# A change to a kernel

A Trainium2 kernel in raw Bass. Each change is traced through the code before it is run; then its result is given, and at the end why.

## The inputs

From the reference program:

~~~python
kernel_name = 'mk_seq_postln_d1_jaxref_r8_0e9e3f'
~~~

The reference program's inputs, by name, type and shape:

~~~text
L0_attn_x: float32 [4, 1024, 256]
L0_attn_Wq: float32 [256, 2048]
L0_attn_Wk: float32 [256, 512]
L0_attn_Wv: float32 [256, 512]
L0_attn_Wo: float32 [2048, 256]
L0_ffn_gate_w: float32 [8, 256]
L0_ffn_w_up: float32 [704, 256]
L0_ffn_w_gate: float32 [704, 256]
L0_ffn_w_down: float32 [256, 704]
L0_ffn_up_A: float32 [8, 16, 256]
L0_ffn_up_B: float32 [8, 704, 16]
L0_ffn_gate_A: float32 [8, 16, 256]
L0_ffn_gate_B: float32 [8, 704, 16]
L0_ffn_down_A: float32 [8, 16, 704]
L0_ffn_down_B: float32 [8, 256, 16]
~~~

## The kernel

This version passes the check below. Parts that the changes do not touch are left out, as marked.

~~~python
from contextlib import ExitStack
from types import SimpleNamespace
import concourse.bass as bass
from concourse import mybir
F32 = mybir.dt.float32
F32R = mybir.dt.float32r
BF16 = mybir.dt.bfloat16
ALU = mybir.AluOpType
ACT = mybir.ActivationFunctionType
AX = mybir.AxisListType
P = 128
D = 256
DC = D // P
B, T = 4, 1024
HEADS, KV, HD, WIN = 16, 4, 128, 64
GT2 = 512
TT2 = GT2 // P
REP = HEADS // KV
GT = 256
GW = GT // WIN
NG = B * T // GT
GPB = T // GT
TT = GT // P
NT = B * T // P
E, R, HID = 8, 16, 704
HC = -(-HID // P)
# ... lines 27 to 30 left out
ER = E * R
FFN_SHAPES = [(DC, HID), (DC, HID), (DC, ER), (DC, ER), (1, HID), (1, HID), (HC, ER), (1, D), (HC, D)]
# ... lines 33 to 36 left out
BIG = 3e38
EPS = 1e-5
HI, LO = 0, 1
# ... lines 40 to 50 left out
def product(eng, out, stationary, moving, chunks, start=True, stop=True):
    last = None
    n = len(chunks) * len(PARTS)
    for k, c in enumerate(chunks):
        for j, (a, b) in enumerate(PARTS):
            m = k * len(PARTS) + j
# ... lines 57 to 62 stand in the diff
    raw_up, raw_gt, raw_up_a, raw_gt_a, raw_up_b, raw_gt_b, raw_down_a, raw_down_b, raw_down = w.raw
    at = [0]
# ... lines 65 to 74 left out
    w.gate = parts(DC, WHOLE)
    w.down = parts(HC, D)
    w.up_a, w.gate_a = parts(DC, ER), parts(DC, ER)
# ... lines 78 to 95 stand in the diff
    top, mask_tok = keep.top, keep.mask_tok
# ... lines 97 to 104 stand in the diff
        n_q, n_k = 2 * DC * HEADS * HD, 2 * DC * KV * HD
        wq_sb, wk_sb, wv_sb = (split_area[:, a:b].rearrange("p (a c n) -> p a c n", a=2, c=DC)
# ... lines 107 to 115 left out
        neg_s = local("neg_s", [P, 2 * GW, P])
        neg_max = local("neg_max", [P, 2 * GW])
        row_sum = local("row_sum", [P, 2 * GW])
# ... lines 119 to 125 stand in the diff
        mean_var = local("mean_var", [P, TT, 2])
# ... lines 127 to 133 stand in the diff
        mask_table = local("mask_table", [P, NG, WIN])
        logits = local("logits", [P, NT * E])
        same = local("same", [P, NT, E])
# ... lines 137 to 150 stand in the diff
        w_hi, w_lo = sem("w_hi"), sem("w_lo")
        ident_ready, masks_ready, filled = sem("ident_ready"), sem("masks_ready"), sem("filled")
# ... lines 153 to 155 left out
        q_done, q_copied = sem("q_done"), sem("q_copied")
# ... lines 157 to 159 left out
        s_done, max_done, exp_done = sem("s_done"), sem("max_done"), sem("exp_done")
        inv_done, prob_ready = sem("inv_done"), sem("prob_ready")
        pt_done, pt_hi, pt_lo = sem("pt_done"), sem("pt_hi"), sem("pt_lo")
        o_done, o_hi, o_lo = sem("o_done"), sem("o_hi"), sem("o_lo")
        wo_done, y_read = sem("wo_done"), sem("y_read")
        stats_done, mean_done, var_ready, rstd_ready, x1_ready = (
            sem("stats_done"), sem("mean_done"), sem("var_ready"), sem("rstd_ready"), sem("x1_ready"))
        x1t_done, x1t_copied, logit_done, logit_copied = (
# ... lines 168 to 174 stand in the diff
        with nc.Block() as block:
            @block.sync
            def _(sp_):
                def load_x(i):
                    need(sp_, xt_done, i)
                    sp_.dma_start(x_in[:, :, :], x_tiles[i]).then_inc(x_loaded, 16)
                def load_res(i):
                    need(sp_, y_read, i)
                    sp_.dma_start(x_res[:, :, :], x_tiles[i]).then_inc(res_loaded, 16)
                def store_x1(i):
                    sp_.wait_ge(x1_ready, i + 1)
                    sp_.dma_start(x1_tiles[i], x1_cur[:, :, :]).then_inc(x1_stored, 16)
                load_x(0)
                sp_.dma_start(raw_wk, wk.rearrange("(c p) n -> p c n", p=P)).then_inc(wk_loaded, 16)
# ... lines 189 to 194 left out
                sp_.dma_start(gate_sb[:, :, :], gate_wt.rearrange("(c p) n -> p c n", p=P)).then_inc(gate_loaded, 16)
                load_x(1)
                for g in range(KV):
                    sp_.wait_ge(w_lo, AT_WQ[g])
                    sp_.dma_start(raw_wo[g], wo_rows[:, g * REP:(g + 1) * REP, :]).then_inc(wo_loaded[g], 16)
                load_x(2)
                load_res(0)
                sp_.wait_ge(w_lo, AT_WO[-1])
                for out, src in ffn_loads:
                    sp_.dma_start(out, src).then_inc(ffn_loaded, 16)
# ... lines 205 to 208 left out
                for i in (NG - 2, NG - 1):
                    load_res(i)
                    store_x1(i - 1)
# ... lines 212 to 219 stand in the diff
                def then_wait(instruction, count):
                    instruction.then_inc(filled, 1)
                    pool.wait_ge(filled, count)
                then_wait(pool.memset(ident[:, :], 0.0), 1)
# ... lines 224 to 246 left out
                first = mask_table[:, :, :].rearrange("p (b g) k -> p b g k", b=B)[:, :, 0, :]
# ... lines 248 to 251 left out
                pool.memset(v_sb[WIN:P, 0, :, :].bitcast(F32), 0.0).then_inc(carry_zero, 1)
                pool.wait_ge(carry_zero, 2)
                pool.memset(minus_half[:, :], -0.5).then_inc(half_ready, 1)
                pool.wait_ge(half_ready, 1)
                for e in range(E):
                    pool.memset(order[:, e:e + 1], float(E - e)).then_inc(order_ready, 1)
                    pool.wait_ge(order_ready, e + 1)
                pool.memset(keep.ones[:, :], 1.0).then_inc(consts_ready, 1)
                pool.wait_ge(consts_ready, 1)
                pool.tensor_copy(keep.ident_bf[:, :], ident[:, :]).then_inc(consts_ready, 1)
# ... lines 262 to 265 left out
                def rstd_of(i):
                    pool.wait_ge(var_ready, i + 1)
# ... lines 268 to 275 stand in the diff
                    pe.wait_ge(x_loaded, 16 * (i + 1))
# ... lines 277 to 323 left out
                def scores(i, g):
                    s = 4 * i + g
                    for b in range(2):
# ... lines 327 to 332 left out
                        for t in range(4):
                            w, pair = 2 * b + t // 2, t % 2
# ... lines 335 to 385 left out
                def group(i, first, last):
                    for g in range(KV):
                        transpose_prob(i, g)
                        if not (last and g == 3):
                            scores(i + (g + 1) // KV, (g + 1) % KV)
                        if not (last and g >= 2):
                            project_q(i + (g + 2) // KV, (g + 2) % KV)
                        head_out(i, g)
                        if g == 1 and not last:
                            transpose_x(i + 1)
                        if g == 2:
                            if not last:
                                project_k(i + 1)
                                pe.wait_ge(xt_lo, i + 2)
                            if not first:
                                transpose_x1(i - 1)
                        if g == 3:
                            if not last:
                                project_v(i + 1)
                            if not first:
                                gate_logits(i - 1)
                        if not (first and g == 0):
                            project_out(i - (g == 0), (g - 1) % KV)
# ... lines 409 to 415 left out
                group(0, True, False)
                pe.wait_ge(gate_loaded, 16)
# ... lines 418 to 424 stand in the diff
            @block.scalar
# ... lines 426 to 431 stand in the diff
                        act.wait_ge(pt_done, 2 * s + b + 1)
                        need(act, o_done, 2 * s + b - 1)
                        act.activation(pt_sb[:, HI, 2 * b:2 * b + 2, :].rearrange("p w n -> p (w n)"),
                                       po[b][:, :], ACT.Copy).then_inc(pt_hi, 1)
                def exps(i, g, b):
                    s = 4 * i + g
                    act.wait_ge(max_done, 2 * s + b + 1)
                    need(act, pt_done, 2 * s + b - 1)
                    for t in range(4):
                        n, w = 4 * b + t, 2 * b + t // 2
                        out, src = prob[:, n, :], neg_s[:, n, :]
                        if w % 2 == 0:
                            out = out.rearrange("p (a k) -> p a k", a=2)[:, ::-1, :]
                            src = src.rearrange("p (a k) -> p a k", a=2)
# ... lines 446 to 482 left out
                def group(i, first, last):
                    for g in range(KV):
# ... lines 485 to 502 left out
                        if last:
                            if g == 0:
                                act.wait_ge(ffn_loaded, 16 * len(ffn_loads))
                                act.wait_ge(k_done, 2 * NG)
# ... lines 507 to 514 stand in the diff
                def split_q(g):
# ... lines 516 to 518 left out
                act.wait_ge(wk_loaded, 16)
# ... lines 520 to 522 left out
                act.wait_ge(wv_loaded, 16)
# ... lines 524 to 534 left out
                group(0, True, False)
# ... lines 536 to 541 stand in the diff
                def lo_part(out, src, hi):
                    return dve.tensor_tensor(out, src, hi.bitcast(F32), ALU.subtract)
                def stand(n):
                    dve.memset(spare[:, n:n + 1], 0.0)
                def prob_lo(i, g):
                    s = 4 * i + g
                    for b in range(2):
                        dve.wait_ge(pt_hi, 2 * s + b + 1)
                        lo_part(pt_sb[:, LO, 2 * b:2 * b + 2, :].rearrange("p w n -> p (w n)"), po[b][:, :],
                                pt_sb[:, HI, 2 * b:2 * b + 2, :].rearrange("p w n -> p (w n)")).then_inc(pt_lo, 1)
# ... lines 552 to 566 left out
                def normalise(i, g):
                    s = 4 * i + g
                    for b in range(2):
# ... lines 570 to 572 left out
                        tiles = prob[:, 4 * b:4 * b + 4, :]
# ... lines 574 to 632 left out
                def group(i, first, last):
                    for g in range(KV):
# ... lines 635 to 654 left out
                        if g == 3:
                            if not last:
# ... lines 657 to 669 stand in the diff
                step, splits_seen = [0], [0]
                def routed(instruction):
# ... lines 672 to 678 stand in the diff
                        return per_tile.unsqueeze(2).to_broadcast([P, count, E])
# ... lines 680 to 697 stand in the diff
                def split_q(g):
                    cols = slice(g * REP * HD, (g + 1) * REP * HD)
# ... lines 700 to 708 left out
                v_lo_of(0)
# ... lines 710 to 732 stand in the diff
        [product_z, c_rows, gated, mixed_sb] = carve(raw, [(4, GT2), (4, GT2), (2, GT2), (1, GT2)])
# ... lines 734 to 740 stand in the diff
        mask_delta = local("mask_delta", [P, GT2])
        parts = local("parts", [P, 2, 3, 2, GT2], F32R)
# ... lines 743 to 750 left out
        mask_wide = local("mask_wide", [P, 2, TT2, ER], BF16)
# ... lines 752 to 754 left out
        diag = local("diag", [2 * B, 2 * B])
# ... lines 756 to 775 stand in the diff
        part_hi, part_lo, down_done = sem("part_hi"), sem("part_lo"), sem("down_done")
# ... lines 777 to 812 left out
        with nc.Block() as block:
            @block.sync
            def _(sp_):
                def load_x1(n):
                    need(sp_, x1t_done, n)
                    sp_.dma_start(x1_in[:, :, :], x1_tiles[n]).then_inc(x1_loaded, 16)
                def load_res(n):
                    need(sp_, out_read, n)
                    sp_.dma_start(x1_res[:, :, :], x1_tiles[n]).then_inc(res_loaded, 16)
# ... lines 822 to 827 stand in the diff
                    load_x1(n + 1)
# ... lines 829 to 833 left out
                sp_.wait_ge(out_stored, 16 * NG2)
            @block.gpsimd
            def _(pool):
                def widen_masks(n):
                    need(pool, mask_done, n)
                    for k in range(2):
                        src = mask_tok[:, k, :, :].rearrange("p t e -> p (t e)")[:, bass.ds(n * (TT2 * E), TT2 * E)]
                        pool.tensor_copy(mask_wide[:, k, :, :].rearrange("p t (e r) -> p (t e) r", r=R),
                                         src.unsqueeze(2).to_broadcast([P, TT2 * E, R])).then_inc(mask_wide_ready, 1)
# ... lines 843 to 850 left out
                def rstd_of(n):
                    pool.wait_ge(var_ready, n + 1)
                    need(pool, norm_done, n)
                    pool.tensor_tensor(rstd[:, :], var_eps[:, :], minus_half[:, :], ALU.pow).then_inc(rstd_ready, 1)
# ... lines 855 to 859 left out
                def z_delta_lo(n, p):
                    pool.wait_ge(z_hi, 4 * n + 2)
                    pool.tensor_tensor(z_delta[:, p, 0, LO, :], product_z[:, 1, :], z_delta[:, p, 0, HI, :].bitcast(F32),
                                       ALU.subtract).then_inc(z_up_delta_lo, 1)
                def sum_y(n):
                    pool.wait_ge(y_read, 2 * n + 2)
                    pool.tensor_tensor(y_masked[:, 0, :], y_masked[:, 0, :], y_masked[:, 1, :], ALU.add).then_inc(y_summed, 1)
                def group(n, p):
                    first = isinstance(n, int) and n == 0
                    last = isinstance(n, int) and n == NG2 - 1
                    if not first:
                        sum_y(n - 1)
                    if not last:
                        second_mask(n + 1, 1 - p)
                    if not first:
                        rstd_of(n - 1)
                    if not (isinstance(n, int) and n >= NG2 - 2):
                        widen_masks(n + 2)
# ... lines 878 to 884 stand in the diff
                widen_masks(1)
# ... lines 886 to 888 left out
                rstd_of(NG2 - 1)
            @block.tensor
# ... lines 891 to 907 stand in the diff
                        for t in range(TT2):
                            last = pe.transpose(banks[k][:, t * P:(t + 1) * P], c_wide[:, k, t, :], ident[:, :])
                    last.then_inc(c_done, 1)
                def low_rank_in(n, p, k):
# ... lines 912 to 918 stand in the diff
                    slot = {1: c_copied, 2: mask_copied, 3: x1t_lo}.get(j)
                    if slot:
                        pe.wait_ge(slot, 2 * n + 2 if n_is_last(n) else 2 * n + 4)
# ... lines 922 to 935 stand in the diff
                                       lambda a, c: z_first[:, p, k, a, :], (0,), start=False)
# ... lines 937 to 958 left out
                def down(n, j):
                    u = HC * n + j
                    if j == 0:
# ... lines 962 to 967 stand in the diff
                                            lambda a, rows: parts[rows, j % 2, 2, a, t * P:(t + 1) * P],
                                            lambda a, rows: down_sb[rows, a, j, :], j, weights_first=False,
# ... lines 970 to 978 left out
                def group(n, p):
                    first = isinstance(n, int) and n == 0
                    last = n_is_last(n)
# ... lines 982 to 987 stand in the diff
                            if j == 0:
                                turn_weights(n + 1, pair[1])
                            elif j == 1:
                                turn_masks(n + 1)
                            elif j == 2:
                                turn_x1(n + 1)
                            elif j >= HC - 2:
                                low_rank_in(n + 1, 1 - p, j - (HC - 2))
                        if j > 0 or not first:
                            before = (n, j - 1) if j > 0 else (n - 1, HC - 1)
                            down_low_rank(*before)
                            if j == 1:
                                if not first:
                                    fold(n - 1)
                                delta(n, p, j)
# ... lines 1003 to 1020 stand in the diff
                fold(NG2 - 1)
            @block.scalar
            def _(act):
# ... lines 1024 to 1037 stand in the diff
                        act.activation(c_rows[:, 2 * p + k, :], banks[k][:, :], ACT.Copy).then_inc(c_copied, 1)
                def z_hi_of(n, p, which, k):
                    act.wait_ge(z_masked, 4 * n + 2 * k + which + 1)
                    act.activation((z_first, z_delta)[which][:, p, k, HI, :], product_z[:, 2 * k + which, :], ACT.Copy).then_inc(z_hi, 1)
# ... lines 1042 to 1051 left out
                def part_hi_of(n, j, k):
# ... lines 1053 to 1059 left out
                    act.activation(parts[rows, j % 2, k, HI, :], gated[rows, k, :] if k < 2 else mixed_sb[rows, 0, :],
                                   ACT.Copy).then_inc(part_hi, 1)
                def y_hi_of(n):
                    act.wait_ge(y_summed, n + 1)
                    need(act, fold_done, n)
                    act.activation(y_parts[:, HI, :], y_masked[:, 0, :], ACT.Copy).then_inc(y_hi, 1)
                def group(n, p):
                    first = isinstance(n, int) and n == 0
# ... lines 1068 to 1073 stand in the diff
                            elif j == 1:
                                copy_masks(n + 1, 1 - p)
                            elif j == 2:
                                turned_hi(n + 1, 1 - p)
                        part_hi_of(n, j, 0)
                        if j >= HC - 2 and not last:
                            z_hi_of(n + 1, 1 - p, 0, j - (HC - 2))
                        silu(n, j, 1)
                        part_hi_of(n, j, 1)
                        part_hi_of(n, j, 2)
                        if j == HC - 2 and not last:
                            z_hi_of(n + 1, 1 - p, 1, 0)
                        if j == 0 and not first:
# ... lines 1087 to 1100 stand in the diff
            def _(dve):
                def lo_part(out_, src, hi):
                    return dve.tensor_tensor(out_, src, hi.bitcast(F32), ALU.subtract)
# ... lines 1104 to 1110 stand in the diff
                        need(dve, z_gate_delta_lo, n)
                        need(dve, z_up_delta_lo, n)
                    for which in range(2):
                        m = mask_rows[:, p, 0, :] if which == 0 else mask_delta[:, :]
                        dve.tensor_tensor(product_z[:, 2 * k + which, :], z_bank[k][:, :], m, ALU.mult).then_inc(z_masked, 1)
                def z_lo_of(n, p, which, k):
                    dve.wait_ge(z_hi, 4 * n + 2 * k + which + 1)
                    both = (z_first, z_delta)[which][:, p, k, :, :]
                    done = z_gate_delta_lo if which == 1 else z_lo
                    lo_part(both[:, LO, :], product_z[:, 2 * k + which, :], both[:, HI, :]).then_inc(done, 1)
                def gate(n, j, k):
# ... lines 1122 to 1124 left out
                    dve.tensor_tensor(gated[rows, k, :], gated[rows, k, :], sums(j)[1], ALU.mult).then_inc(gate_done, 1)
# ... lines 1126 to 1180 left out
                def group(n, p):
                    first = isinstance(n, int) and n == 0
# ... lines 1183 to 1211 left out
                def softmax_step(instruction):
                    step[0] += 1
                    instruction.then_inc(soft, 1)
                    dve.wait_ge(soft, step[0])
                by_seq = top[:, :, :].rearrange("p k (b t) -> p (k b) t", t=TPB)
                softmax_step(dve.tensor_reduce(tile_max[:, :], by_seq, AX.X, ALU.max))
# ... lines 1218 to 1239 stand in the diff
                add_out(NG2 - 1)
                norm_stats(NG2 - 1)
                norm_apply(NG2 - 1)
def build(nc, x, wq, wk, wv, wo, gate_wt, w_up, w_gate, w_down, up_a, up_b, gate_a, gate_b, down_a, down_b, out):
    x1_dram = nc.dram_tensor("x1_dram", [B * T, D], F32, kind="Internal").ap()
    with ExitStack() as ctx:
        def sem(name):
            return ctx.enter_context(nc.semaphore(name))
        def sbuf(name, shape, dt=F32):
# ... lines 1249 to 1258 stand in the diff
        def by_rows(w):
# ... lines 1260 to 1268 left out
        attention_phase(nc, sem, raw, split_area, experts, x, wq, wk, wv, wo, gate_wt, ffn_loads, x1_dram, keep)
        expert_phase(nc, sem, raw, experts, x1_dram, out, keep)
# ... lines 1271 to 1294 left out
~~~

## The check

Each version is built for the chip and then run in the instruction-level simulator with its race detector on. The run must end, and the outputs must be finite and agree with the reference within bounds. A version can fail by a data race, a semaphore race, a deadlock, NaN or inf, wrong values, a read of memory that it has not written, or a refusal by the build. The simulator fills memory that was never written with NaN and refuses most reads of bytes that still belong to an earlier tile.

## Change 1, to the kernel above

~~~diff
--- before.py
+++ after.py
@@ -57,6 +57,19 @@
             last = eng.matmul(out, stationary(a, c), moving(b, c), start=start and m == 0,
                               stop=stop and m == n - 1, skip_group_check=True)
     return last
+def turn_tiles(pe, banks, tokens, ident):
+    last = None
+    for c in range(DC):
+        for t in range(TT2):
+            last = pe.transpose(banks[c][:, t * P:(t + 1) * P], tokens[:, t, c * P:(c + 1) * P], ident[:, :])
+    return last
+def turn_mask_tiles(pe, banks, mask_wide, ident_bf):
+    last = None
+    for k in range(2):
+        for t in range(TT2):
+            last = pe.matmul(banks[k][:, t * P:(t + 1) * P], mask_wide[:, k, t, :], ident_bf[:, :],
+                             start=True, stop=True)
+    return last
 def expert_weights(raw, split_area, up_b, gate_b):
     w = SimpleNamespace()
     w.raw = carve(raw, FFN_SHAPES)
@@ -78,18 +91,21 @@
     w.down_a = parts(HC, ER)
     w.down_b = parts(D)
     w.up_b, w.gate_b = up_b, gate_b
+    start = sum(a * b for a, b in FFN_SHAPES[0:2])
+    w.first_mask_wide = raw[:, start:start + 2 * DC * ER].bitcast(BF16).rearrange("p (k t n) -> p k t n", k=2, t=TT2)
     whole, last_gate, last_up = slice(0, WHOLE), slice(WHOLE, WHOLE + HLAST), slice(WHOLE + HLAST, HPAD)
     tail = slice(WHOLE, HID)
     w.pads = [up_b[:, :, last_gate], gate_b[:, :, last_up]]
     w.splits = [
         [(lambda a: w.up_a[:, a, :, :], raw_up_a), (lambda a: w.gate_a[:, a, :, :], raw_gt_a),
-         (lambda a: w.up_b[:, a, whole], raw_up_b[:, 0, whole])],
-        [(lambda a: w.up_b[:, a, last_up], raw_up_b[:, 0, tail]), (lambda a: w.gate_b[:, a, 0:HID], raw_gt_b[:, 0, :]),
-         (lambda a: w.down_a[:, a, :, :], raw_down_a), (lambda a: w.down_b[:, a, :], raw_down_b[:, 0, :])],
+         (lambda a: w.up_b[:, a, whole], raw_up_b[:, 0, whole]), (lambda a: w.up_b[:, a, last_up], raw_up_b[:, 0, tail])],
+        [(lambda a: w.gate_b[:, a, 0:HID], raw_gt_b[:, 0, :]), (lambda a: w.down_a[:, a, :, :], raw_down_a),
+         (lambda a: w.down_b[:, a, :], raw_down_b[:, 0, :])],
         [(lambda a: w.up[:, a, :, whole], raw_up[:, :, whole]), (lambda a: w.up[:, a, :, last_up], raw_up[:, :, tail]),
          (lambda a: w.up[:, a, :, last_gate], raw_gt[:, :, tail])],
-        [(lambda a: w.gate[:, a, :, :], raw_gt[:, :, whole]), (lambda a: w.down[:, a, :, :], raw_down)],
+        [(lambda a: w.gate[:, a, :, :], raw_gt[:, :, whole])],
     ]
+    w.raw_down = raw_down
     return w
 def attention_phase(nc, sem, raw, split_area, experts, x, wq, wk, wv, wo, gate_wt, ffn_loads, x1_dram, keep):
     ident, ffn_loaded = keep.ident, keep.ffn_loaded
@@ -97,8 +113,6 @@
     with ExitStack() as ctx:
         def local(name, shape, dt=F32):
             return ctx.enter_context(nc.sbuf_tensor("attn_" + name, shape, dt))
-        def bank(name):
-            return ctx.enter_context(nc.psum_tensor("attn_" + name, [P, 512], F32))
         raw_wq = [carve(raw[:, g * RQ:], [(DC, REP * HD)])[0] for g in range(KV)]
         raw_wo = [carve(raw[:, g * RQ:], [(REP, D)])[0] for g in range(KV)]
         raw_wk, raw_wv = carve(raw[:, KV * RQ:], [(DC, KV * HD), (DC, KV * HD)])
@@ -119,7 +133,8 @@
         spare = local("spare", [P, 2 * KV + 1])
         row_inv = local("row_inv", [P, 2 * GW])
         prob = local("prob", [P, 2 * GW, P])
-        pt_sb = local("pt_sb", [P, 2, GW, REP * WIN], F32R)
+        pt_sb = keep.turned[:, :, :].rearrange("p a (w n) -> p a w n", w=GW)
+        x1t_first = keep.turned[:, :, :].rearrange("p a (c n) -> p a c n", c=DC)
         o_sb = local("o_sb", [P, 2, 2, TT, REP, P], F32R)
         summed = local("summed", [P, TT, D])
         stats = local("stats", [P, TT, 6])
@@ -127,7 +142,7 @@
         var_eps = local("var_eps", [P, TT])
         minus_half = keep.minus_half
         rstd = local("rstd", [P, TT])
-        x1_cur = local("x1_cur", [P, TT, D])
+        x1_cur = keep.x1_cur
         x1t = local("x1t", [P, DC, GT])
         mask = local("mask", [P, P])
         mask_first = local("mask_first", [P, P])
@@ -137,14 +152,14 @@
         order = local("order", [P, E])
         chosen = local("chosen", [P, 2, NT, E])
         key = local("key", [P, NT])
-        qp = [bank("qp0"), bank("qp1")]
-        sp = [bank("sp0"), bank("sp1")]
-        po = [bank("po0"), bank("po1")]
-        yp = bank("yp")
-        mp = bank("mp")
+        qp = keep.banks[0:2]
+        sp = keep.banks[2:4]
+        po = keep.banks[4:6]
+        yp = keep.banks[6]
+        mp = keep.banks[7]
         x_loaded, res_loaded = sem("x_loaded"), sem("res_loaded")
-        wk_loaded, wv_loaded, gate_loaded, x1_stored = (
-            sem("wk_loaded"), sem("wv_loaded"), sem("gate_loaded"), sem("x1_stored"))
+        wk_loaded, wv_loaded, gate_loaded = sem("wk_loaded"), sem("wv_loaded"), sem("gate_loaded")
+        x1_stored = keep.x1_stored
         wq_loaded = [sem(f"wq_loaded{g}") for g in range(KV)]
         wo_loaded = [sem(f"wo_loaded{g}") for g in range(KV)]
         AT_WK, AT_WQ, AT_WV, AT_WO = 1, (2, 4, 5, 6), 3, (7, 8, 9, 10)
@@ -168,7 +183,8 @@
             sem("x1t_done"), sem("x1t_copied"), sem("logit_done"), sem("logit_copied"))
         mask_set = sem("mask_set")
         order_ready, consts_ready = sem("order_ready"), sem("consts_ready")
-        route = sem("route")
+        route, ROUTED_EARLY = sem("route"), 13
+        EARLY = (NG - 3) * TT
         e_hi, e_lo = sem("e_hi"), sem("e_lo")
         x_tiles = x.rearrange("(n t p) d -> n p t d", t=TT, p=P)
         x1_tiles = x1_dram.rearrange("(n t p) d -> n p t d", t=TT, p=P)
@@ -212,8 +228,6 @@
                 sp_.dma_start(keep.x1_in[:, :, :], x1_dram.rearrange("(n t p) d -> n p t d", t=TT2, p=P)[0])\
                     .then_inc(keep.x1_loaded, 16)
                 store_x1(NG - 1)
-                sp_.wait_ge(x1_stored, 16 * NG)
-                sp_.wait_ge(keep.x1_loaded, 16)
                 sp_.wait_ge(ffn_loaded, 16 * len(ffn_loads))
             @block.gpsimd
             def _(pool):
@@ -268,8 +282,15 @@
                     need(pool, x1_ready, i)
                     pool.tensor_tensor(rstd[:, :], var_eps[:, :], minus_half[:, 0:TT], ALU.pow).then_inc(rstd_ready, 1)
                 rstd_of(0)
-                with pool.Fori(1, NG) as i:
+                with pool.Fori(1, NG - 1) as i:
                     rstd_of(i)
+                pool.wait_ge(route, ROUTED_EARLY)
+                pool.wait_ge(e_lo, 2)
+                for k in range(2):
+                    src = mask_tok[:, k, 0:TT2, :].rearrange("p t e -> p (t e)")
+                    pool.tensor_copy(experts.first_mask_wide[:, k, :, :].rearrange("p t (e r) -> p (t e) r", r=R),
+                                     src.unsqueeze(2).to_broadcast([P, TT2 * E, R])).then_inc(keep.mask_wide_ready, 1)
+                rstd_of(NG - 1)
             @block.tensor
             def _(pe):
                 def transpose_x(i):
@@ -418,7 +439,18 @@
                 with pe.Fori(1, NG - 1) as i:
                     group(i, False, False)
                 group(NG - 1, False, True)
+                pe.wait_ge(keep.x1_loaded, 16)
+                pe.wait_ge(q_copied, 8 * NG)
+                turn_tiles(pe, qp, keep.x1_in, ident).then_inc(keep.x1t_done, 1)
                 project_out(NG - 1, KV - 1)
+                pe.wait_ge(keep.x1t_lo, 2)
+                pe.wait_ge(e_lo, 2)
+                pe.wait_ge(max_done, 8 * NG)
+                for bank, w in ((qp[1], experts.up_a), (sp[1], experts.gate_a)):
+                    product(pe, bank[:, :], lambda a, c: w[:, a, c, :],
+                            lambda a, c: x1t_first[:, a, c, :], range(DC)).then_inc(keep.z_done, 1)
+                pe.wait_ge(keep.mask_wide_ready, 2)
+                turn_mask_tiles(pe, (qp[0], po[1]), experts.first_mask_wide, keep.ident_bf).then_inc(keep.mask_done, 1)
                 pe.wait_ge(logit_copied, NG - 1)
                 transpose_x1(NG - 1)
                 gate_logits(NG - 1)
@@ -426,6 +458,9 @@
             def _(act):
                 def split_hi(out, raw):
                     act.activation(out, raw, ACT.Copy).then_inc(w_hi, 1)
+                def split_experts(g):
+                    for out, src in experts.splits[g]:
+                        act.activation(out(HI), src, ACT.Copy).then_inc(e_hi, 1)
                 def prob_hi(i, g):
                     s = 4 * i + g
                     for b in range(2):
@@ -507,8 +542,8 @@
                                 act.wait_ge(v_done, 2 * NG)
                             if g == 2:
                                 act.wait_ge(q_done, 8 * NG)
-                            for out, src in experts.splits[g]:
-                                act.activation(out(HI), src, ACT.Copy).then_inc(e_hi, 1)
+                            if g < KV - 1:
+                                split_experts(g)
                         if first:
                             act.wait_ge(wo_loaded[g], 16)
                             split_hi(wo_sb[:, HI, g * REP:(g + 1) * REP, :], raw_wo[g])
@@ -536,6 +571,11 @@
                 with act.Fori(1, NG - 1) as i:
                     group(i, False, False)
                 group(NG - 1, False, True)
+                act.wait_ge(o_done, 8 * NG)
+                act.wait_ge(keep.x1t_done, 1)
+                for c in range(DC):
+                    act.activation(x1t_first[:, HI, c, :], qp[c][:, :], ACT.Copy).then_inc(keep.x1t_hi, 1)
+                split_experts(KV - 1)
                 copy_x1t(NG - 1)
             @block.vector
             def _(dve):
@@ -657,13 +697,10 @@
                                 v_lo_of(i + 1)
                             if not first:
                                 copy_logits(i - 1)
-                        if last:
-                            if g == 0:
-                                select(0, (NG - 2) * TT)
-                            for out, src in experts.splits[g]:
-                                splits_seen[0] += 1
-                                dve.wait_ge(e_hi, splits_seen[0])
-                                lo_part(out(LO), src, out(HI)).then_inc(e_lo, 1)
+                        if isinstance(i, int) and i == NG - 2 and g in (0, 2):
+                            select(g // 2, 0, EARLY)
+                        if last and g < KV - 1:
+                            split_experts(g)
                         if first:
                             heads = slice(g * REP, (g + 1) * REP)
                             split_lo(wo_sb[:, LO, heads, :], raw_wo[g], wo_sb[:, HI, heads, :], AT_WO[g])
@@ -672,7 +709,7 @@
                     step[0] += 1
                     instruction.then_inc(route, 1)
                     dve.wait_ge(route, step[0])
-                def select(first_tile, end_tile):
+                def select(k, first_tile, end_tile):
                     tiles = slice(first_tile, end_tile)
                     count = end_tile - first_tile
                     def wide(per_tile):
@@ -680,18 +717,23 @@
                     every = logits[:, :].rearrange("p (t e) -> p t e", e=E)[:, tiles, :]
                     orders = order[:, :].unsqueeze(1).to_broadcast([P, count, E])
                     eq = same[:, tiles, :]
-                    for k in range(2):
-                        if k == 1:
-                            routed(dve.scalar_tensor_tensor(out=every, in0=chosen[:, 0, tiles, :], scalar=-BIG, in1=every,
-                                                            op0=ALU.mult, op1=ALU.add))
-                        routed(dve.tensor_reduce(top[:, k, tiles], every, AX.X, ALU.max))
-                        routed(dve.tensor_tensor(eq, every, wide(top[:, k, tiles]), ALU.is_equal))
-                        routed(dve.tensor_tensor(eq, eq, orders, ALU.mult))
-                        routed(dve.tensor_reduce(key[:, tiles], eq, AX.X, ALU.max))
-                        routed(dve.tensor_tensor(chosen[:, k, tiles, :], eq, wide(key[:, tiles]), ALU.is_equal))
-                    dve.tensor_scalar(mask_tok[:, 0, tiles, :], chosen[:, 0, tiles, :], 2.0, None, ALU.mult)
-                    routed(dve.tensor_tensor(eq, chosen[:, 1, tiles, :], chosen[:, 0, tiles, :], ALU.subtract))
-                    routed(dve.tensor_scalar(mask_tok[:, 1, tiles, :], eq, 2.0, None, ALU.mult))
+                    if k == 1:
+                        routed(dve.scalar_tensor_tensor(out=every, in0=chosen[:, 0, tiles, :], scalar=-BIG, in1=every,
+                                                        op0=ALU.mult, op1=ALU.add))
+                    routed(dve.tensor_reduce(top[:, k, tiles], every, AX.X, ALU.max))
+                    routed(dve.tensor_tensor(eq, every, wide(top[:, k, tiles]), ALU.is_equal))
+                    routed(dve.tensor_tensor(eq, eq, orders, ALU.mult))
+                    routed(dve.tensor_reduce(key[:, tiles], eq, AX.X, ALU.max))
+                    routed(dve.tensor_tensor(chosen[:, k, tiles, :], eq, wide(key[:, tiles]), ALU.is_equal))
+                    if k == 1:
+                        dve.tensor_scalar(mask_tok[:, 0, tiles, :], chosen[:, 0, tiles, :], 2.0, None, ALU.mult)
+                        routed(dve.tensor_tensor(eq, chosen[:, 1, tiles, :], chosen[:, 0, tiles, :], ALU.subtract))
+                        routed(dve.tensor_scalar(mask_tok[:, 1, tiles, :], eq, 2.0, None, ALU.mult))
+                def split_experts(g):
+                    for out, src in experts.splits[g]:
+                        splits_seen[0] += 1
+                        dve.wait_ge(e_hi, splits_seen[0])
+                        lo_part(out(LO), src, out(HI)).then_inc(e_lo, 1)
                 def split_lo(out, raw, hi, n):
                     dve.wait_ge(w_hi, n)
                     lo_part(out, raw, hi).then_inc(w_lo, 1)
@@ -710,23 +752,27 @@
                 split_q(2)
                 split_q(3)
                 group(0, True, False)
-                with dve.Fori(1, NG - 1) as i:
+                with dve.Fori(1, NG - 2) as i:
                     group(i, False, False)
                 dve.wait_ge(order_ready, E)
+                group(NG - 2, False, False)
                 group(NG - 1, False, True)
+                for c in range(DC):
+                    dve.wait_ge(keep.x1t_hi, c + 1)
+                    lo_part(x1t_first[:, LO, c, :], qp[c][:, :], x1t_first[:, HI, c, :]).then_inc(keep.x1t_lo, 1)
                 norm_stats(NG - 1)
                 norm_apply(NG - 1)
+                split_experts(KV - 1)
                 copy_logits(NG - 1)
                 dve.wait_ge(logit_copied, NG)
-                select((NG - 2) * TT, NT)
+                select(0, EARLY, NT)
+                select(1, EARLY, NT)
 def expert_phase(nc, sem, raw, experts, x1_dram, out, keep):
     NG2 = B * T // GT2
     TPB = T // P
     with ExitStack() as ctx:
         def local(name, shape, dt=F32):
             return ctx.enter_context(nc.sbuf_tensor("ffn_" + name, shape, dt))
-        def bank(name):
-            return ctx.enter_context(nc.psum_tensor("ffn_" + name, [P, 512], F32))
         up_sb, gt_sb, down_sb = experts.up, experts.gate, experts.down
         up_a_sb, gt_a_sb, down_a_sb = experts.up_a, experts.gate_a, experts.down_a
         up_b_sb, gt_b_sb, down_b_sb = experts.up_b, experts.gate_b, experts.down_b
@@ -734,7 +780,7 @@
         ident, x1_in, x1_loaded, top, mask_tok = keep.ident, keep.x1_in, keep.x1_loaded, keep.top, keep.mask_tok
         minus_half, ident_bf, ones = keep.minus_half, keep.ident_bf, keep.ones
         x1_res = local("x1_res", [P, TT2, D])
-        x1t = local("x1t", [P, 2, 2, DC, GT2], F32R)
+        x1t = [keep.turned[:, :, :].rearrange("p a (c n) -> p a c n", c=DC), local("x1t", [P, 2, DC, GT2], F32R)]
         z_first = local("z_first", [P, 2, 2, 2, GT2], F32R)
         z_delta = local("z_delta", [P, 2, 2, 2, GT2], F32R)
         mask_rows = local("mask_rows", [P, 2, 2, GT2])
@@ -756,20 +802,24 @@
         tile_sum = local("tile_sum", [P, 2 * B])
         seq_inv = local("seq_inv", [P, 2 * B])
         weight = local("weight", [P, 2, NT])
-        pair = [(bank("u0"), bank("g0")), (bank("u1"), bank("g1"))]
+        banks = keep.banks
+        pair = [(banks[2], banks[3]), (banks[0], banks[1])]
         z_bank = [pair[1][1], pair[0][1]]
-        yb = [bank("y0"), bank("y1")]
-        ob = [bank("out0"), bank("out1")]
+        yb = banks[4:6]
+        ob = banks[6:8]
         res_loaded, out_stored = sem("res_loaded2"), sem("out_stored")
+        down_hi, down_lo = sem("down_hi"), sem("down_lo")
         soft = sem("soft")
         max_turned, max_spread, exp_done, sum_spread = (
             sem("max_turned"), sem("max_spread"), sem("exp_done2"), sem("sum_spread"))
         weight_ready = sem("weight_ready")
-        mask_wide_ready, c_wide_ready = sem("mask_wide_ready"), sem("c_wide_ready")
-        x1t_done, x1t_hi, x1t_lo = sem("x1t_done2"), sem("x1t_hi"), sem("x1t_lo")
-        mask_done, mask_copied, second_ready = sem("mask_done"), sem("mask_copied"), sem("second_ready")
+        mask_wide_ready, c_wide_ready = keep.mask_wide_ready, sem("c_wide_ready")
+        x1t_done, x1t_hi, x1t_lo = keep.x1t_done, keep.x1t_hi, keep.x1t_lo
+        mask_done = keep.mask_done
+        mask_copied, second_ready = sem("mask_copied"), sem("second_ready")
         c_done, c_copied = sem("c_done"), sem("c_copied")
-        z_done, z_masked, z_hi, z_lo = sem("z_done"), sem("z_masked"), sem("z_hi"), sem("z_lo")
+        z_done = keep.z_done
+        z_masked, z_hi, z_lo = sem("z_masked"), sem("z_hi"), sem("z_lo")
         z_up_delta_lo, z_gate_delta_lo = sem("z_up_delta_lo"), sem("z_gate_delta_lo")
         base_done, delta_done, silu_done = sem("base_done"), sem("delta_done"), sem("silu_done")
         gate_done, scale_done, mix_done = sem("gate_done"), sem("scale_done"), sem("mix_done")
@@ -822,6 +872,7 @@
                 def store(n):
                     sp_.wait_ge(norm_done, n + 1)
                     sp_.dma_start(out_tiles[n], summed[:, :, :]).then_inc(out_stored, 16)
+                sp_.wait_ge(keep.x1_stored, 16 * NG)
                 load_x1(1)
                 load_res(0)
                 with sp_.Fori(1, NG2 - 1) as n:
@@ -878,7 +929,6 @@
                         widen_weights(n + 2)
                     if not last:
                         z_delta_lo(n + 1, 1 - p)
-                widen_masks(0)
                 widen_weights(0)
                 z_delta_lo(0, 0)
                 widen_weights(1)
@@ -891,17 +941,10 @@
             def _(pe):
                 def turn_x1(n):
                     pe.wait_ge(x1_loaded, 16 * (n + 1))
-                    for c in range(DC):
-                        for t in range(TT2):
-                            last = pe.transpose(pair[1][c][:, t * P:(t + 1) * P], x1_in[:, t, c * P:(c + 1) * P], ident[:, :])
-                    last.then_inc(x1t_done, 1)
+                    turn_tiles(pe, pair[1], x1_in, ident).then_inc(x1t_done, 1)
                 def turn_masks(n):
                     pe.wait_ge(mask_wide_ready, 2 * n + 2)
-                    for k in range(2):
-                        for t in range(TT2):
-                            last = pe.matmul(pair[0][k][:, t * P:(t + 1) * P], mask_wide[:, k, t, :], ident_bf[:, :],
-                                             start=True, stop=True)
-                    last.then_inc(mask_done, 1)
+                    turn_mask_tiles(pe, pair[0], mask_wide, ident_bf).then_inc(mask_done, 1)
                 def turn_weights(n, banks):
                     pe.wait_ge(c_wide_ready, 2 * n + 2)
                     for k in range(2):
@@ -912,7 +955,7 @@
                     pe.wait_ge(x1t_lo, 2 * n + 2)
                     w = (up_a_sb, gt_a_sb)[k]
                     product(pe, z_bank[k][:, :], lambda a, c: w[:, a, c, :],
-                            lambda a, c: x1t[:, p, a, c, :], range(DC)).then_inc(z_done, 1)
+                            lambda a, c: x1t[p][:, a, c, :], range(DC)).then_inc(z_done, 1)
                 def base(n, p, j):
                     u = HC * n + j
                     need(pe, gate_done, 2 * u - 2)
@@ -922,14 +965,14 @@
                     cols = slice(j * P, (j + 1) * P)
                     if j == HC - 1:
                         product(pe, pair[j % 2][0][:, :], lambda a, c: up_sb[:, a, c, cols],
-                                lambda a, c: x1t[:, p, a, c, :], range(DC), stop=False)
+                                lambda a, c: x1t[p][:, a, c, :], range(DC), stop=False)
                     for k, (w, wb) in enumerate(((up_sb, up_b_sb), (gt_sb, gt_b_sb))):
                         bank_ = pair[j % 2][0 if j == HC - 1 else k]
                         if j == 0 and k == 1:
                             pe.wait_ge(z_masked, 4 * n + 4)
                         if j < HC - 1:
                             product(pe, bank_[:, :], lambda a, c: w[:, a, c, cols],
-                                    lambda a, c: x1t[:, p, a, c, :], range(DC), stop=False)
+                                    lambda a, c: x1t[p][:, a, c, :], range(DC), stop=False)
                         if j == 0:
                             pe.wait_ge(z_lo, 2 * n + k + 1)
                         last = product(pe, bank_[:, :], lambda a, c: wb[:, a, cols],
@@ -962,6 +1005,8 @@
                         need(pe, out_read, n)
                         if isinstance(n, int) and n == 0:
                             pe.wait_ge(c_copied, 2)
+                        if isinstance(n, int) and n == 0:
+                            pe.wait_ge(down_lo, 1)
                     pe.wait_ge(part_lo, 3 * u + 3)
                     for t in range(TT2):
                         last = down_product(pe, ob[t // 2][:, (t % 2) * D:(t % 2 + 1) * D],
@@ -982,6 +1027,8 @@
                     for j in range(HC):
                         u = HC * n + j
                         base(n, p, j)
+                        if j == 0 and first:
+                            turn_weights(0, ob)
                         if not last:
                             if j != 3:
                                 need(pe, gate_done, 2 * u)
@@ -1003,18 +1050,12 @@
                             down(*before)
                         if j != 1:
                             delta(n, p, j)
-                turn_x1(0)
                 pe.wait_ge(soft, 1)
                 pe.transpose(ob[0][0:2 * B, 0:P], tile_max[:, :], ident[:, :]).then_inc(max_turned, 1)
                 pe.wait_ge(soft, 3)
                 pe.matmul(ob[0][:, 128:128 + 2 * B], ones[0:2 * B, :], diag[:, :], start=True, stop=True).then_inc(max_spread, 1)
-                turn_masks(0)
-                low_rank_in(0, 0, 0)
                 pe.wait_ge(soft, 5)
                 pe.matmul(ob[1][:, 0:2 * B], ones[:, :], tile_sum[:, :], start=True, stop=True).then_inc(sum_spread, 1)
-                pe.wait_ge(mask_copied, 2)
-                low_rank_in(0, 0, 1)
-                turn_weights(0, ob)
                 each_group(pe, group)
                 down_low_rank(NG2 - 1, HC - 1)
                 down(NG2 - 1, HC - 1)
@@ -1024,14 +1065,14 @@
                 def turned_hi(n, p):
                     for c in range(DC):
                         act.wait_ge(x1t_done, n + 1)
-                        act.activation(x1t[:, p, HI, c, :], pair[1][c][:, :], ACT.Copy).then_inc(x1t_hi, 1)
-                def copy_masks(n, p):
+                        act.activation(x1t[p][:, HI, c, :], pair[1][c][:, :], ACT.Copy).then_inc(x1t_hi, 1)
+                def copy_masks(n, p, banks=pair[0]):
                     act.wait_ge(mask_done, n + 1)
                     need(act, y_read, 2 * n - 2)
-                    act.activation(mask_rows[:, p, 0, :], pair[0][0][:, :], ACT.Copy).then_inc(mask_copied, 1)
+                    act.activation(mask_rows[:, p, 0, :], banks[0][:, :], ACT.Copy).then_inc(mask_copied, 1)
                     need(act, z_masked, 4 * n)
                     need(act, second_ready, n)
-                    act.activation(mask_delta[:, :], pair[0][1][:, :], ACT.Copy).then_inc(mask_copied, 1)
+                    act.activation(mask_delta[:, :], banks[1][:, :], ACT.Copy).then_inc(mask_copied, 1)
                 def copy_weights(n, p, banks):
                     act.wait_ge(c_done, n + 1)
                     for k in range(2):
@@ -1068,6 +1109,8 @@
                     last = isinstance(n, int) and n == NG2 - 1
                     for j in range(HC):
                         silu(n, j, 0)
+                        if j == 0 and first:
+                            copy_weights(0, 0, ob)
                         if not last:
                             if j == 0:
                                 copy_weights(n + 1, 1 - p, pair[1])
@@ -1087,14 +1130,13 @@
                             y_hi_of(n - 1)
                         if j == HC - 1 and not last:
                             z_hi_of(n + 1, 1 - p, 1, 1)
-                turned_hi(0, 0)
-                act.wait_ge(soft, 4)
-                act.activation(top[:, :, :], top[:, :, :], ACT.Exp).then_inc(exp_done, 1)
-                copy_masks(0, 0)
+                copy_masks(0, 0, (pair[1][0], yb[1]))
                 for k in range(2):
                     for which in range(2):
                         z_hi_of(0, 0, which, k)
-                copy_weights(0, 0, ob)
+                act.wait_ge(soft, 4)
+                act.activation(top[:, :, :], top[:, :, :], ACT.Exp).then_inc(exp_done, 1)
+                act.activation(down_sb[:, HI, :, :], experts.raw_down, ACT.Copy).then_inc(down_hi, 1)
                 each_group(act, group)
                 y_hi_of(NG2 - 1)
             @block.vector
@@ -1104,7 +1146,7 @@
                 def turned_lo(n, p):
                     for c in range(DC):
                         dve.wait_ge(x1t_hi, 2 * n + c + 1)
-                        lo_part(x1t[:, p, LO, c, :], pair[1][c][:, :], x1t[:, p, HI, c, :]).then_inc(x1t_lo, 1)
+                        lo_part(x1t[p][:, LO, c, :], pair[1][c][:, :], x1t[p][:, HI, c, :]).then_inc(x1t_lo, 1)
                 def mask_z(n, p, k):
                     dve.wait_ge(z_done, 2 * n + k + 1)
                     if k == 0:
@@ -1218,22 +1260,23 @@
                 dve.wait_ge(max_turned, 1)
                 softmax_step(dve.tensor_reduce(seq_max[:, :], ob[0][0:2 * B, 0:P], AX.X, ALU.max))
                 softmax_step(dve.tensor_scalar(diag[:, :], ident[0:2 * B, 0:2 * B], seq_max[:, 0:1], None, ALU.mult))
-                turned_lo(0, 0)
+                dve.wait_ge(mask_copied, 2)
+                mask_z(0, 0, 0)
                 dve.wait_ge(max_spread, 1)
                 softmax_step(dve.tensor_tensor(by_seq, by_seq, ob[0][:, 128:128 + 2 * B].unsqueeze(2).to_broadcast([P, 2 * B, TPB]),
                                                ALU.subtract))
+                mask_z(0, 0, 1)
                 dve.wait_ge(exp_done, 1)
                 softmax_step(dve.tensor_reduce(tile_sum[:, :], by_seq, AX.X, ALU.add))
+                z_lo_of(0, 0, 0, 0)
                 dve.wait_ge(sum_spread, 1)
                 softmax_step(dve.reciprocal(seq_inv[:, :], ob[1][:, 0:2 * B]))
                 dve.tensor_tensor(weight[:, :, :].rearrange("p k (b t) -> p (k b) t", t=TPB), by_seq,
                                   seq_inv[:, :].unsqueeze(2).to_broadcast([P, 2 * B, TPB]), ALU.mult).then_inc(weight_ready, 1)
-                dve.wait_ge(mask_copied, 2)
-                mask_z(0, 0, 0)
-                z_lo_of(0, 0, 0, 0)
-                mask_z(0, 0, 1)
                 z_lo_of(0, 0, 0, 1)
                 z_lo_of(0, 0, 1, 1)
+                dve.wait_ge(down_hi, 1)
+                lo_part(down_sb[:, LO, :, :], experts.raw_down, down_sb[:, HI, :, :]).then_inc(down_lo, 1)
                 each_group(dve, group)
                 mask_y(NG2 - 1, 1)
                 y_lo_of(NG2 - 1)
@@ -1249,10 +1292,16 @@
             return ctx.enter_context(nc.sbuf_tensor(name, shape, dt))
         keep = SimpleNamespace(
             ident=sbuf("ident", [P, P]), ident_bf=sbuf("ident_bf", [P, P], BF16), ones=sbuf("ones", [P, P]),
-            minus_half=sbuf("minus_half", [P, TT2]), x1_in=sbuf("x1_in", [P, TT2, D]),
+            minus_half=sbuf("minus_half", [P, TT2]),
+            x1_cur=sbuf("x1_cur", [P, TT, D]),
+            x1_in=sbuf("x1_in", [P, TT2, D]),
             top=sbuf("top", [P, 2, NT]),
             mask_tok=sbuf("mask_tok", [P, 2, NT, E], BF16),
-            ffn_loaded=sem("ffn_loaded"), x1_loaded=sem("x1_loaded2"))
+            turned=sbuf("turned", [P, 2, DC * GT2], F32R),
+            banks=[ctx.enter_context(nc.psum_tensor(f"bank{k}", [P, 512], F32)) for k in range(8)],
+            ffn_loaded=sem("ffn_loaded"), x1_loaded=sem("x1_loaded2"), x1_stored=sem("x1_stored"),
+            x1t_done=sem("x1t_done2"), x1t_hi=sem("x1t_hi"), x1t_lo=sem("x1t_lo"), z_done=sem("z_done"),
+            mask_wide_ready=sem("mask_wide_ready"), mask_done=sem("mask_done"))
         raw = sbuf("raw", [P, RAW])
         split_area = sbuf("split_area", [P, 2 * DC * (HEADS + 2 * KV) * HD], F32R)
         experts = expert_weights(raw, split_area, sbuf("up_b_sb", [P, 2, HPAD], F32R), sbuf("gt_b_sb", [P, 2, HPAD], F32R))
~~~

### Trace

1. The hunks in order.
 - Helpers `turn_tiles` and `turn_mask_tiles` are new.
 - `first_mask_wide` is a BF16 view of `raw`. The split lists go from 3+4+3+2 to 4+3+3+1, and `raw_down` is kept.
 - `pt_sb` and `x1t_first` become views of `keep.turned`. `x1_cur`, `x1_stored` and eight PSUM banks move into `keep`.
 - SP drops two waits, on `x1_stored` and `x1_loaded`.
 - Pool widens the first masks before `rstd_of(NG - 1)`.
 - PE turns x1 tile 0, forms the low-rank z and turns the masks inside attention.
 - ACT and DVE gain the x1t copies. DVE splits `select` by `k` with `EARLY`.
 - The expert phase loses its group-0 preamble, reorders the softmax and splits `down` there, with new semaphores `down_hi` and `down_lo`.

2. `first_mask_wide`: `FFN_SHAPES[0:2]` gives start 2·704·2 = 2816. The length 2·DC·ER = 512 words is 1024 bf16 = 2·4·128. The carve order puts `raw_up_a` and `raw_gt_a` exactly at 2816..3328. Can Pool overwrite them before they are split? Pool has `wait_ge(e_lo, 2)`; the first two splits are `up_a` and `gate_a`, and each low part follows its high part. Both raw readers are finished.

3. Is `ROUTED_EARLY = 13` right? `select(0)` routes 5 times; `select(1)` routes 1+5+2 = 8; the sum is 13. The `mask_tok[:, 0]` write has no increment of its own, but two later DVE instructions carry route 12 and 13, and the Trainium skill's PSUM page states that VectorE's queue is strict FIFO and that updates fire at completion. Pool therefore reads tiles 0..3 of both masks after they are written.

4. Are the early logits present? EARLY = 13·2 = 26 tiles, groups 0 to 12. `copy_logits(i - 1)` runs at g = 3 of group i, so group 13 copies group 12, and the selects sit in group 14 at g = 0 and g = 2. Group 14 is now unrolled after `Fori(1, NG - 2)`, whose last trip is 13. `k == 1` edits logits in tiles 0..25 only, while later copies write tiles 26..31. The same distance separated copy and select in the old placement. The final calls cover 26..32, k = 0 then 1. Every tile is selected once.

5. `turned` is 2·1024 elements, equal to 2·4·256 for `pt_sb`. ACT overwrites the HI half after `o_done` 8·NG, that is, after every head_out has read `pt_sb`, both halves. DVE writes LO after `x1t_hi`. Nothing still reads the old probabilities.

6. PSUM in attention. `turn_tiles` writes banks 0, 1 after `q_copied` 8·NG; `q_done` counts to 8·NG as well, and the increment lines of `q_copied` are left out. ACT and DVE read the banks; PE waits `x1t_lo` 2 before overwriting bank 1 with z up and bank 0 with mask 0. Bank 3 (`sp[1]`) waits `max_done` 8·NG, the total for 2 per s. Bank 5 (`po[1]`): its prob contents were drained before the last head_out, and `project_out(NG - 1, KV - 1)` is issued earlier. Its own waits are left out, but it consumes the copied heads. The bank uses of transpose_x1 and gate_logits are left out too.

7. Is there a cycle at the attention tail? PE waits `x1_loaded` 16; SP issues that load after `store_x1(NG - 2)`, which needs x1_ready NG-1, hence `rstd_of(NG - 2)`, the last trip of Pool's `Fori(1, NG - 1)`. Pool then waits route 13 (DVE group 14) and `e_lo` 2 (DVE group 15, g = 0), and neither needs rstd 15. DVE waits `x1t_hi`; ACT waits `x1t_done` 1, which precedes PE's project_out. DVE's norm_stats(15) follows project_out, and PE's next wait, `x1t_lo` 2, precedes norm_stats on DVE. Gate split: e_hi reaches 4+3+3+1 = 11, and `splits_seen` counts the same lists. The chain drains.

8. Removed SP waits: the last store can be in flight over the block end. `x1_cur` and `x1_stored` live in `keep`, so no expert tile takes those bytes. The expert SP waits 16·NG, the full count of 16 stores, before `load_x1(1)` and `load_res(0)`. The x1_in tile was awaited by PE inside attention, and `load_x1(1)` needs `x1t_done` 1. Both moved duties are met.

9. Bank names across phases. pair = [(2,3),(0,1)], so `z_bank` = [1, 3], matching `qp[1]` and `sp[1]`. copy_masks reads `pair[1][0]` = 0 and `yb[1]` = 5, matching `(qp[0], po[1])`. Attention leaves counts x1t_done 1, x1t_hi 2, x1t_lo 2, z_done 2, mask_wide_ready 2 and mask_done 1: exactly what the old n = 0 preamble left. For n = 1 the waits are 2, 4, 4 and so on, unchanged.

10. Does PE overwrite a handed-over bank too early? base(0,0,0) writes bank 2 first, then waits `z_masked` 4 before bank 3. That wait implies bank 1 and bank 3 were read; mask_z waited for `mask_copied` 2, so banks 0 and 5 were read too. `turn_weights(1, pair[1])` into banks 0, 1 comes later in PE order. Yb uses come later still.

11. Expert startup by hand. DVE: soft 1, 2, 3, `mask_copied` 2, mask_z k=0, `max_spread`, soft 4, mask_z k=1, then `exp_done`. ACT: masks, four z_hi waiting z_masked 1..4, then soft 4 and Exp. All four z_masked come before DVE's wait on exp. PE gives max_spread after soft 3 and sum_spread after soft 5. DVE z_lo waits z_hi 1, 3, 4; Pool takes z_hi 2 after widening weights 0, which needs only `weight_ready`. `down_hi` follows Exp. No loop arises.

12. `turn_weights(0, ob)` moved after base(0). Its `c_wide_ready` 2 depends on weight_ready, after DVE read `ob[0]` and `ob[1]`. Pool's widening for group 1 may wait for `c_done` 1; PE reaches turn_weights(0) needing z_lo from DVE only. ACT copies group 0 after silu(0,0,0), before group 1. down(0) keeps `c_copied` 2. This closes too.

13. `raw_down` must survive into the expert phase. Its offset is 2816+512+1408+768+256 = 5760. The expert carve of `raw` is 2048+2048+1024+512 = 5632 words, so it ends 128 words below. PE's down(0, 0) waits `down_lo` 1, set before DVE's groups, and the low part follows the high part.

14. Space: attention trades `pt_sb` for `turned`; the expert phase halves x1t by 8 KiB against `turned` and carries `x1_cur`, 2 KiB more. The total cannot be formed. PSUM is eight banks of 2 KiB, the full eight. Indexing `x1t[p]` needs a Python p; each_group's lines are left out.

15. The printed lines show no fault. The riskiest new access is the mask and z handover in banks 0, 1, 3, 5 across the phases, closed by `pe.wait_ge(z_masked, 4 * n + 4)` on top of `mask_copied` 2. What remains open is in left-out lines: `q_copied`, each_group and the space total. The forecast is a pass.

Verdict before the run: it passes the check (chance of passing: 82 in 100).

### Result

The version passed the check.

## Why change 1 passed

A near version failed with a data race:

~~~text
RaceCondition: Single-core race (core 0)
WRITE(ffn_c_wide) without proper synchronization with prior op READ(attn_x1_cur) that updates x1_stored to 256, but this WRITE only waited on x1_stored >= 240. The prior op is SDMA packets on HWDGE queue of SP (qSPDynamicHW) engines 0,1,2,3,4,5,6,7,8,9,10,11,12,13,14,15 (#72 on engine 0).
Prior Instruction I-126 :  SP DMACopy wait:S[x1_ready]>=16 out=[dt.float32@x1_dram_set+983040:[[256, 128], [32768, 2], [1, 256]]] in=[dt.float32@attn_x1_cur_set:[[512, 128], [256, 2], [1, 256]]] queue=qSPDynamicHW mode=Copy oob_is_err=True cce_op=AluOpType.bypass single_packet=False ant_dge_precooked=True  update:S[x1_stored]+=16
[cut]
~~~

From that version to this one:

~~~diff
--- before.py
+++ after.py
@@ -143,5 +143,5 @@
         minus_half = keep.minus_half
         rstd = local("rstd", [P, TT])
-        x1_cur = local("x1_cur", [P, TT, D])
+        x1_cur = keep.x1_cur
         x1t = local("x1t", [P, DC, GT])
         mask = local("mask", [P, P])
@@ -1293,5 +1293,7 @@
         keep = SimpleNamespace(
             ident=sbuf("ident", [P, P]), ident_bf=sbuf("ident_bf", [P, P], BF16), ones=sbuf("ones", [P, P]),
-            minus_half=sbuf("minus_half", [P, TT2]), x1_in=sbuf("x1_in", [P, TT2, D]),
+            minus_half=sbuf("minus_half", [P, TT2]),
+            x1_cur=sbuf("x1_cur", [P, TT, D]),
+            x1_in=sbuf("x1_in", [P, TT2, D]),
             top=sbuf("top", [P, 2, NT]),
             mask_tok=sbuf("mask_tok", [P, 2, NT, E], BF16),
~~~

The change deletes `sp_.wait_ge(x1_stored, 16 * NG)` at the end of attention's SP stream, so the last `x1_tiles` store can still be reading `x1_cur` when the expert phase starts. What keeps this safe is `x1_cur=sbuf("x1_cur", [P, TT, D])` in `keep`, used through `x1_cur = keep.x1_cur`: those bytes belong to no expert tile. The DRAM side is kept by the expert SP's `sp_.wait_ge(keep.x1_stored, 16 * NG)` before `load_x1(1)`.

The near version still had `local("x1_cur", ...)`, freed with attention's stack. Its message shows WRITE(ffn_c_wide) against READ(attn_x1_cur) by I-126, the last store: that store waits `x1_ready` 16 and brings `x1_stored` to 256, while the write was ordered only after 240, which is 15 stores. Only the two allocation hunks differ between the versions.

The rule comes from the message and the code: bytes that a DMA still reads may be reused by an engine's write behind its full completion count, not behind a lower count of that semaphore. The Trainium skill agrees that, of the values of a DMA's completion semaphore, only the full count tells that the DMA has finished.

The trace in hindsight. The forecast was right. Step 8 decided it: the store may be in flight over the block end, `x1_cur` lives in `keep`, and SP waits 16·16 = 256. The near run confirms that hazard; step 15 ranked the bank handover as riskier.

Step 12 is false in "needing z_lo from DVE only": before `turn_weights(0, ob)` PE also waits `soft` 1, 3 and 5 and, inside `base`, `z_masked` 4. DVE raises all of these, so its conclusion stands.

Steps 5, 6, 11 and 12 leaned on left-out lines: `head_out`, the `q_copied` increments, `widen_weights`. Step 14 left open the space total and whether `x1t[p]` gets a Python `p`. The pass settles these for the simulator; no chip run is shown.

To carry over. When a change removes a phase-end wait on a DMA store, check that the store's SBUF source stays allocated until something waits for the full count. Check separately that the later reader of the DRAM it writes waits for that count.
